# A change to a kernel

A Trainium2 kernel in raw Bass. Each change is traced through the code before it is run; then its result is given, and at the end why.

## The inputs

The reference program's inputs, by name, type and shape:

~~~text
x: float32 [256, 1024]
src: int32 [8192]
dst: int32 [8192]
L0_gnn_W_hh: float32 [2048, 1024]
L0_gnn_b_hh: float32 [1024]
L0_gnn_W_oo: float32 [2048, 1024]
L0_gnn_b_oo: float32 [1024]
L0_gnn_W_ho: float32 [2048, 1024]
L0_gnn_b_ho: float32 [1024]
L0_gnn_W_a: float32 [1024, 1]
L0_gnn_b_a: float32 [1]
L0_gnn_W_hn: float32 [2048, 1024]
L0_gnn_b_hn: float32 [1024]
L0_gnn_W_on: float32 [2048, 1024]
L0_gnn_b_on: float32 [1024]
L0_ffn_hasher_w: float32 [32, 1024]
L0_ffn_keys: float32 [256, 32]
L0_ffn_values_down: float32 [256, 1024, 32]
L0_ffn_values_up: float32 [256, 32, 1024]
L0_ffn_scale: float32 [1]
~~~

## The kernel

This version passes the check below. Parts that the changes do not touch are left out, as marked.

~~~python
from contextlib import ExitStack
import concourse.bass as bass
from concourse import mybir
from concourse.alu_op_type import AluOpType as ALU
F32 = mybir.dt.float32
F32R = mybir.dt.float32r
BF16 = mybir.dt.bfloat16
F16 = mybir.dt.float16
I32 = mybir.dt.int32
U32 = mybir.dt.uint32
ACT = mybir.ActivationFunctionType
RMAX = bass.bass_isa.ReduceOp.max
P = 128
N = 256
NT = N // P
D = 1024
# ... lines 17 to 24 stand in the diff
FIRST_TILE = [0, 1, HEAD]
JT = ET - HEAD
# ... lines 27 to 32 stand in the diff
ROW = 80
CHUNKS = (JT + CHUNK - 1) // CHUNK
STACK_BASE = (64, 0, 128, 192)
STACK_HI = (0, 64, 0, 64)
STACK_BLOCK = (1, 0, 2, 3)
PART = 16
XP = 256
PD = 32
TOPK = 4
GX = 16
NG = XP // GX
UNIT = 4096
# ... lines 45 to 50 left out
def gnn_ffn(nc, x, src, dst, W_hh, b_hh, W_oo, b_oo, W_ho, b_ho, W_a, b_a, W_hn, b_hn, W_on, b_on,
            hasher_w, keys, values_down, values_up, scale, out):
    ctx = ExitStack()
    with ctx:
        def sb(name, shape, dt=F32, where=ctx):
            return where.enter_context(nc.sbuf_tensor(name, shape, dt))
        def sem(name):
            return ctx.enter_context(nc.semaphore(name))
        raw = sb("raw", [P, 2, UNIT])
# ... lines 60 to 63 left out
        with ExitStack() as beneath:
            keep = sb("keep", [P, 5, JT], F32, beneath)
# ... lines 66 to 73 stand in the diff
        node, block_pos, rel_neg, spare, row_no, scale_b, ba_b = (
            small[:, a:b] for a, b in ((0, 2), (2, 6), (6, 7), (7, 8), (8, 9), (9, 10), (10, 11)))
        sel_ones = small[0:5, 11:12]
        ident = sb("ident", [P, P])
# ... lines 78 to 80 left out
        sel = sb("sel", [5, 5, P], F32R)
# ... lines 82 to 85 left out
        segmax = sb("segmax", [P, N])
        segall = sb("segall", [P, N])
        logit = sb("logit", [P, COLS])
        peak = sb("peak", [P, COLS])
# ... lines 90 to 92 left out
        idx_col = sb("idx_col", [P, 2, ET])
        slot_idx = sb("slot_idx", [P, 2, WN])
        slot_idx16 = sb("slot_idx16", [P, 2, WN], F16)
        bucket_first = sb("bucket_first", [P, NBK])
        stats = sb("stats", [P, NT, 2, 6])
        mv = sb("mv", [P, NT, 2])
        ln = sb("ln", [P, 5, NT])
# ... lines 100 to 109 left out
        pen = sb("pen", [P, WN, NH], BF16)
        oh_src = sb("oh_src", [P, WN, NH], F16)
        with ExitStack() as early:
            idx_rows = sb("idx_rows", [ET, 2, P], I32, early)
            idx_rowf = sb("idx_rowf", [ET, 2, P], F32, early)
            bias = sb("bias", [5, D], F32, early)
        with ExitStack() as edge:
            tab_src = sb("tab_src", [P, 4, D], F32R, edge)
            with ExitStack() as sorting:
# ... lines 119 to 126 left out
                place = sb("place", [P, NBK, JT], F32, sorting)
# ... lines 128 to 136 stand in the diff
        win_block = (ex, ex_lo)
        same = peak[:, 0:NH].bitcast(F16).rearrange("p (s n) -> p s n", s=2)
# ... lines 139 to 141 left out
        dst_rows = tab_dst[:].rearrange("p b n -> p (b n)")
# ... lines 143 to 148 stand in the diff
        keys_n = sb("keys_n", [P, NT, 2 * PD])
        keysT = sb("keysT", [2 * PD, XP])
        with ExitStack() as late:
            pT = sb("pT", [P, NT, N], F32, late)
# ... lines 153 to 163 stand in the diff
        top = sb("top", [P, NT, 8])
# ... lines 165 to 167 left out
        tsum = sb("tsum", [P, NT, 2])
# ... lines 169 to 174 stand in the diff
        def pairs_hl(b):
            return bank(4 + b)[0:NH, :].rearrange("p (k a n) -> p k a n", k=4, a=2)
        turned_cn = [[bank(b, 2).rearrange("p (c n) -> p c n", c=C) for b in both] for both in ((0, 2), (6, 2))]
        high_cn = bank(4, 4).rearrange("p (c n) -> p c n", c=C)
# ... lines 179 to 187 left out
        lo_ready = [sem(f"lo_ready{s}") for s in range(2)]
        used = [sem(f"used{s}") for s in range(2)]
        consts = sem("consts")
        pool_chain = sem("pool_chain")
# ... lines 192 to 196 left out
        nflo_ready = sem("nflo_ready")
# ... lines 198 to 203 stand in the diff
        featlo_ready = sem("featlo_ready")
# ... lines 205 to 226 left out
        win_src = sem("win_src")
# ... lines 228 to 234 stand in the diff
        tabhi_ready = sem("tabhi_ready")
        tablo_ready = sem("tablo_ready")
        onehot_ready = sem("onehot_ready")
        gap_ready = sem("gap_ready")
        gathered = sem("gathered")
# ... lines 240 to 252 stand in the diff
        hash_turned = sem("hash_turned")
        hash_ready = sem("hash_ready")
        paired = sem("paired")
# ... lines 256 to 258 left out
        pTn_ready = sem("pTn_ready")
# ... lines 260 to 266 stand in the diff
        sim_done = sem("sim_done")
# ... lines 268 to 280 left out
        def rows(w, half, quarter):
# ... lines 282 to 289 left out
        def half(t, s, j, down=False):
            flat = t[:, s, j * UNIT // 2:(j + 1) * UNIT // 2]
            if not down:
                return flat
# ... lines 294 to 305 stand in the diff
            x_v = x.rearrange("(t p) n -> p t n", p=P)
            for t in range(NT):
# ... lines 308 to 315 stand in the diff
                    for a in range(2):
                        sp.dma_start(keys_n[:, :, a * PD:(a + 1) * PD], keys.rearrange("(t p) w -> p t w", p=P))\
                            .then_inc(hash_loaded, 16)
                for j, there in enumerate((loaded, loaded_late)):
                    if n:
                        sp.wait_ge(lo_ready[s], 2 * n - 1 + j)
                    two = raw[:, s, :].rearrange("p (c n) -> p c n", c=4)[:, 2 * j:2 * j + 2, :]
                    sp.dma_start(two, unit_source[u][:, 2 * j:2 * j + 2, :]).then_inc(there[s], 16)
                if u == 1:
                    for q, b in enumerate((b_hh, b_oo, b_ho, b_hn, b_on)):
                        sp.dma_start(bias[q:q + 1, :], b.rearrange("(a n) -> a n", a=1)).then_inc(small_loaded, 16)
# ... lines 327 to 350 left out
        def _(pool):
# ... lines 352 to 355 left out
            def constant(ins):
                made[0] += 1
                ins.then_inc(consts, 1)
                pool.wait_ge(consts, made[0])
            nc.gpsimd.memset(ident[:], 0.0).then_inc(pool_chain, 1)
            nc.gpsimd.memset(sel_ones[:], 1.0).then_inc(pool_chain, 1)
            pool.wait_ge(pool_chain, 2)
# ... lines 363 to 367 left out
            constant(nc.gpsimd.iota(row_no[:], pattern=[[0, 1]], base=0, channel_multiplier=1,
                                    allow_small_or_imprecise_dtypes=True))
# ... lines 370 to 378 stand in the diff
            constant(nc.gpsimd.memset(segmax[:], NEVER))
# ... lines 380 to 390 left out
            def head_destinations(i):
                for b in range(4):
# ... lines 393 to 398 stand in the diff
# ... lines 399 to 407 left out
            pool.wait_ge(gathered, HEAD)
            for w in range(WN):
                nc.gpsimd.tensor_scalar(same[:, w % 2, :], iota16[:, 1:NH + 1], slot_idx[:, 1, w:w + 1], None,
                                        ALU.is_equal).then_inc(win_same, 1)
                nc.gpsimd.tensor_scalar(oh_src[:, w, :], iota16[:, 1:NH + 1], slot_idx[:, 0, w:w + 1], None,
                                        ALU.is_equal).then_inc(win_src, 1)
                pool.wait_ge(win_same, w + 1)
# ... lines 415 to 428 stand in the diff
# ... lines 429 to 431 left out
            def root(k, first, last):
                act.wait_ge(var_ready, k)
# ... lines 434 to 442 stand in the diff
                    if not first:
                        act.wait_ge(used[s], 2 * n + (0 if other else j - 1))
                    nc.scalar.activation(half(whi, s, j, down), half(raw, s, j, down), ACT.Copy)\
                        .then_inc(hi_ready[s], 1)
            root(1, 0, NT)
            for t in range(NT):
                act.wait_ge(norm_ready, t + 1)
                nc.scalar.activation(nf_hi[:, t, :], nf[:, t, :], ACT.Copy).then_inc(nfhi_ready, 1)
# ... lines 451 to 539 left out
# ... lines 540 to 550 stand in the diff
                act.wait_ge(gap_ready, i + 1)
                if i >= 2:
# ... lines 553 to 582 stand in the diff
            hi(1, SLOT_W, down=True, other=True)
            turn_hi(1, 1)
            act.wait_ge(top_ready, 1)
            for t in range(NT):
                nc.scalar.activation(tope[:, t, 0:TOPK], tope[:, t, TOPK:2 * TOPK], ACT.Exp,
                                     accum_out=tsum[:, t, 0:1]).then_inc(tope_ready, 1)
            d_cols = bank(4, 2)
            t_cols = bank(6, 2)
            def silu(g, s=1):
                act.wait_ge(used[s], 2 * g + 2 * (SLOT_W + 1 - s))
# ... lines 593 to 610 left out
        def _(dve):
            links = [0]
            def link(ins):
                links[0] += 1
                ins.then_inc(chain, 1)
                dve.wait_ge(chain, links[0])
            def lo(s, n, down=False, parts=(0, 1)):
                for j in parts:
                    dve.wait_ge(hi_ready[s], 2 * n + (j + 1))
                    nc.vector.tensor_tensor(half(wlo, s, j, down), half(raw, s, j, down),
                                            half(whi, s, j, down).bitcast(F32), ALU.subtract)\
                        .then_inc(lo_ready[s], 1)
            def layer_norm(k, tiles, meanwhile=None):
# ... lines 624 to 646 left out
                for t in tiles:
                    nc.vector.tensor_scalar(nf[:, t, :], xt[:, t, :], mv[:, t, 0:1], ln[:, 4, t:t + 1],
# ... lines 649 to 658 stand in the diff
                for a in range(2):
                    for j, number in enumerate((row_no[:, 0:1], node[:, 1:2])):
# ... lines 661 to 757 left out
            def decode():
                dve.wait_ge(permuted, CHUNKS)
                values = bank(6)[:, 0:2 * WN].rearrange("p (a w) -> p a w", a=2)
                nc.vector.tensor_tensor(slot_idx16[:], values, part_idx[:], ALU.add)
                nc.vector.tensor_tensor(slot_idx[:], values, part_idx[:], ALU.add).then_inc(decoded, 1)
# ... lines 763 to 769 stand in the diff
            dve.wait_ge(bias_ready, 1)
            nc.vector.tensor_tensor(bias_lo[:], bias[:], bias_hi[:].bitcast(F32), ALU.subtract).then_inc(bias_ready, 1)
            lo(1, 1)
            dve.wait_ge(smallT, 1)
            nc.vector.tensor_copy(idx_col[:].rearrange("p a t -> p (a t)"), bank(6)[:, 0:2 * ET]).then_inc(small_ready, 1)
            lo(0, 2)
            def table_lo(k, h, quarters=range(4)):
                tab = (tab_src, tab_dst)[h]
                for q in quarters:
                    at, b = STACK_HI[q], STACK_BLOCK[q]
# ... lines 780 to 782 left out
            def dot(i, q):
                dve.wait_ge(gathered, i + 1)
                nc.vector.scalar_tensor_tensor(out=bank(q, 2), in0=bank(q, 2), scalar=0.0, in1=wa_b[:],
                                               op0=ALU.max, op1=ALU.mult,
                                               accum_out=logit[:, i:i + 1]).then_inc(dot_done, 1)
# ... lines 788 to 841 left out
            def block_columns(g):
                some = slice(g * REGS, min((g + 1) * REGS, WN))
                return nc.values_load_multi_w_load_instructions(
                    win_row[0:1, 2, some], engines=[dve.engine], min_val=0, max_val=3 * NH,
                    skip_runtime_bounds_check_because="three comparisons with 0 or 1 as result, times 64")[1]
            def window_peak(w, at):
# ... lines 848 to 850 left out
                some = segmax[:, bass.ds(at, NH)]
# ... lines 852 to 854 left out
            for w in range(WN):
# ... lines 856 to 860 left out
                if w % REGS == 0:
                    columns = block_columns(w // REGS)
                at = columns[w % REGS]
# ... lines 864 to 887 stand in the diff
            link(nc.vector.tensor_copy(ex_hi[:], ex_16[:]))
# ... lines 889 to 899 stand in the diff
                        some = slice(n * PART, min((n + 1) * PART, WN))
# ... lines 901 to 910 stand in the diff
                nc.vector.tensor_tensor(o, pairs_hl(b)[:, :, 1, :], o, ALU.add).then_inc(pT_ready, 1)
# ... lines 912 to 918 left out
            turned_hash = bank(7)[:, 0:C * PD].rearrange("p (c w) -> p c w", c=C)
# ... lines 920 to 942 stand in the diff
            turn_lo(1, 0)
            lo(1, SLOT_W, down=True, parts=(0,))
            turn_lo(1, 1)
            dve.wait_ge(hT_done, 1)
            nc.vector.tensor_copy(hT_sb[:], bank(1)[0:2 * PD, 0:N]).then_inc(hT_copied, 1)
# ... lines 948 to 1002 left out
        def _(pe):
            def transpose(o, i):
                k = i.shape[0]
                return nc.tensor.transpose(o, i, ident[0:k, 0:k])
# ... lines 1007 to 1028 left out
            def three(o, a_hi, a_lo, b_hi, b_lo, start, stop):
                nc.tensor.matmul(o, a_hi, b_hi, start=start, stop=False)
                nc.tensor.matmul(o, a_lo, b_hi, start=False, stop=False)
                return nc.tensor.matmul(o, a_hi, b_lo, start=False, stop=stop)
            def add_bias(o, rows, g, start=True, stop=False):
                cols = slice(g * HALF, (g + 1) * HALF)
                nc.tensor.matmul(o, rows, bias_hi[:, cols], start=start, stop=False)
                return nc.tensor.matmul(o, rows, bias_lo[:, cols], start=False, stop=stop)
# ... lines 1037 to 1113 left out
            def project(k, h):
                if h == 1:
                    for t in range(NT):
                        for g in range(2):
                            add_bias(bank(4 + 2 * t + g), sel[:, k, :], g)
# ... lines 1119 to 1125 stand in the diff
                    return last
                def ready(c):
                    if c % 2 == 0:
                        pe.wait_ge(lo_ready[c // 4], 2 * (2 * k + h) + (c % 4) // 2 + 1)
# ... lines 1130 to 1139 left out
                for t in range(NT):
                    for c in range(together, C):
# ... lines 1142 to 1146 left out
                        if c % 2 == 1 and t == 1:
                            last.then_inc(used[1], 1)
                        if k == 1 and (t, c) == (0, C - 1):
# ... lines 1150 to 1156 stand in the diff
                        pe.wait_ge(featlo_ready, s + 1)
                    for cc in range(4):
                        if cc % 2 == 0:
                            pe.wait_ge(lo_ready[s], 2 * h + cc // 2 + 1)
# ... lines 1161 to 1202 left out
            for i in range(WN // 2):
# ... lines 1204 to 1206 left out
                for w in (2 * i, 2 * i + 1):
# ... lines 1208 to 1210 left out
                    if w >= 3:
                        pe.wait_ge(dot_done, HEAD + w - 2)
# ... lines 1213 to 1259 stand in the diff
                pe.wait_ge(headsrc_ready, i + 1)
# ... lines 1261 to 1275 stand in the diff
                pair_head(i)
            for n in range((WN + REGS - 1) // REGS):
# ... lines 1278 to 1280 left out
# ... lines 1281 to 1288 stand in the diff
            pe.wait_ge(hash_loaded, 48)
            for c in range(C):
                transpose(bank(7)[:, c * PD:(c + 1) * PD], hash_w[:].rearrange("w (q c) -> w c q", c=C)[:, c, :])
# ... lines 1292 to 1317 stand in the diff
                    if c % 4 == 0:
                        pe.wait_ge(lo_ready[1], 2 * g + (2 * (SLOT_W - 1) + c // 4 + 1))
# ... lines 1320 to 1323 left out
                    if c % 4 == 3:
                        last.then_inc(used[1], 1)
# ... lines 1326 to 1336 left out
            def up(g, part):
                pe.wait_ge(lo_ready[0], 2 * g + (2 * (SLOT_W + 1) + part + 1))
# ... lines 1339 to 1342 left out
                last.then_inc(used[0], 1)
            turn(1, 0)
            pe.wait_ge(turned_hi, NT + 1)
            for c in range(C):
# ... lines 1347 to 1362 stand in the diff
                last = down_part(0, c, 1)
                if c % 4 == 3:
                    last.then_inc(used[0], 1)
# ... lines 1366 to 1418 left out
~~~

## The check

Each version is built for the chip and then run in the instruction-level simulator with its race detector on. The run must end, and the outputs must be finite and agree with the reference within bounds. A version can fail by a data race, a semaphore race, a deadlock, NaN or inf, wrong values, a read of memory that it has not written, or a refusal by the build. The simulator fills memory that was never written with NaN and refuses most reads of bytes that still belong to an earlier tile.

## Change 1, to the kernel above

~~~diff
--- before.py
+++ after.py
@@ -17,8 +17,8 @@
 C = D // P
 HALF = 512
 NH = 64
-PADN = N + 2 * NH
-PADZ = N + NH
+TURNED = 2 * N
+TURNED_OWN = TURNED + P
 E = 8192
 ET = E // P
 HEAD = 6
@@ -27,6 +27,8 @@
 NBK = 16
 WN = JT + NBK
 COLS = HEAD + WN
+IN_NF = 32
+IN_RAW = 16
 CHUNK = 4
 REGS = 8
 EARLY = 4
@@ -66,8 +68,7 @@
         xt = sb("xt", [P, NT, D])
         wa_b = xt[:, 1, :]
         nf = sb("nf", [P, NT, D])
-        nT_hi = sb("nT_hi", [P, C, PADN], F32R)
-        nT_lo = sb("nT_lo", [P, C, PADN], F32R)
+        nT = sb("nT", [P, C, TURNED_OWN], F32R)
         iota = sb("iota", [P, N])
         iota16 = sb("iota16", [P, N], F16)
         small = sb("small", [P, 48])
@@ -128,9 +129,18 @@
                 slot = sb("slot", [P, JT], F32, sorting)
                 slot_i = sb("slot_i", [P, 3, JT], I32, sorting)
             tab_dst = sb("tab_dst", [P, 4, D], F32R, edge)
+            with ExitStack() as looped:
+                node_tail = sb("node_tail", [P, WN - IN_NF - IN_RAW, P], BF16, looped)
             chunk_gap = sb("chunk_gap", [P, CHUNK, WN], F16, edge)
             part_idx = sb("part_idx", [P, 2, WN], F16, edge)
             head_gap = sb("head_gap", [P, 4, P], F16, edge)
+        node_first = nf[:].rearrange("p t n -> p (t n)").bitcast(BF16).rearrange("p (w e) -> p w e", e=P)
+        node_last = raw[:, 1, 0:D].bitcast(BF16).rearrange("p (w e) -> p w e", e=P)
+        def node_hot(w, count=1):
+            kept, at = ((node_first, w) if w < IN_NF else (node_tail, w - IN_NF) if w < WN - IN_RAW
+                        else (node_last, w - (WN - IN_RAW)))
+            some = kept[:, at:at + count, :]
+            return some[:, 0, :] if count == 1 else some
         pen_head = segall
         gap = segall[:].bitcast(F16)
         ex_hi = logit
@@ -143,6 +153,10 @@
         feat_hi = tab_dst[:, 0:2, :].rearrange("p a (c e) -> p (a c) e", e=P)
         feat_lo = tab_dst[:, 2:4, :].rearrange("p a (c e) -> p (a c) e", e=P)
         nf_hi, nf_lo = (wlo[:, 1, NT * D * k:NT * D * (k + 1)].rearrange("p (t n) -> p t n", t=NT) for k in range(2))
+        seg_top = bucket_first[0:NH, 0:4]
+        seg_part = bucket_first[0:NH, 4:8].bitcast(BF16)[:, 0:4]
+        seg_rest = bucket_first[0:NH, 8:12]
+        seg_rows = bucket_first[:, 12:16].bitcast(BF16).rearrange("p (b k) -> p b k", k=2)
         ones = sb("ones", [P, P])
         hash_w = sb("hash_w", [PD, D])
         hash2 = sb("hash2", [P, C, 2 * PD], F32R)
@@ -153,11 +167,14 @@
             rden = sb("rden", [P, N], F32, late)
             with ExitStack() as pairs:
                 head_src = sb("head_src", [P, HEAD, N], F16, pairs)
-                head_dst = sb("head_dst", [P, 2, 2, N], F16, pairs)
-                oh_dst = sb("oh_dst", [P, 2, WN, NH], F16, pairs)
-            junk2 = oh_dst[:, 0, 0:16, :].bitcast(BF16).rearrange("p (s k) n -> p s (k n)", s=4)
-            zT_hi = sb("zT_hi", [P, C, PADZ], F32R, late)
-            zT_lo = sb("zT_lo", [P, C, PADZ], F32R, late)
+                head_dst = sb("head_dst", [P, HEAD, 4, 2, NH], F16, pairs)
+                oh_dst = sb("oh_dst", [P, WN, 2, NH], F16, pairs)
+            junk2 = oh_dst[:, 0:8, :, :].bitcast(BF16).rearrange("p (s k) a n -> p s (k a n)", s=4)
+            spread_out = oh_dst[:].rearrange("p w a n -> p (w a n)").bitcast(F32)
+            block_peak = spread_out[:, 512:512 + 8 * ROW].rearrange("p (w b) -> p w b", b=8)
+            in_block = spread_out[:, 1152:1152 + 4 * ROW].rearrange("p (w b) -> p w b", b=4)
+            seg_diag = spread_out[0:NH, 1472:1472 + N].rearrange("p (b n) -> p b n", b=4)
+            zT = sb("zT", [P, C, TURNED], F32R, late)
         hT_sb = sb("hT_sb", [2 * PD, N])
         gT_hi = sb("gT_hi", [P, BLOCKS, N], F32R)
         gT_lo = sb("gT_lo", [P, BLOCKS, N], F32R)
@@ -169,6 +186,7 @@
         route = sb("route", [P, NT, XP])
         act_g = sb("act_g", [P, NT, GX * PD])
         gw = sb("gw", [P, NT, GX * PD])
+        fold = gw[:].rearrange("p t n -> p (t n)")
         ps = ctx.enter_context(nc.psum_tensor("ps", [P, 8 * HALF], F32))
         def bank(b, n=1):
             return ps[:, b * HALF:(b + n) * HALF]
@@ -198,6 +216,7 @@
         turned = sem("turned")
         turned_hi = sem("turned_hi")
         turned_lo = sem("turned_lo")
+        both_ready = sem("both_ready")
         picker_ready = sem("picker_ready")
         feat_done = sem("feat_done")
         feathi_ready = sem("feathi_ready")
@@ -228,7 +247,6 @@
         head_ready = sem("head_ready")
         headsrc_ready = sem("headsrc_ready")
         headdst_ready = sem("headdst_ready")
-        head_paired = sem("head_paired")
         smallT = sem("smallT")
         small_ready = sem("small_ready")
         table_done = sem("table_done")
@@ -240,13 +258,20 @@
         pen_ready = sem("pen_ready")
         dot_done = sem("dot_done")
         seg_done = sem("seg_done")
-        segall_ready = sem("segall_ready")
+        hot_kept = sem("hot_kept")
+        seg_turned = sem("seg_turned")
+        diag_ready = sem("diag_ready")
+        seg_spread = sem("seg_spread")
+        segrows_ready = sem("segrows_ready")
+        blocks_peaked = sem("blocks_peaked")
+        nf_again = sem("nf_again")
+        first_done = sem("first_done")
+        fold_ready = sem("fold_ready")
         peak_done = sem("peak_done")
         diff_ready = sem("diff_ready")
         ex_ready = sem("ex_ready")
         ex_split = sem("ex_split")
         oh_ready = sem("oh_ready")
-        z_zeroed = sem("z_zeroed")
         bias_ready = sem("bias_ready")
         x_again = sem("x_again")
         hash_loaded = sem("hash_loaded")
@@ -260,7 +285,7 @@
         z_ready = sem("z_ready")
         zhi_ready = sem("zhi_ready")
         zlo_ready = sem("zlo_ready")
-        nodes_done = sem("nodes_done")
+        folded = sem("folded")
         x2_ready = sem("x2_ready")
         hT_done = sem("hT_done")
         hT_copied = sem("hT_copied")
@@ -294,12 +319,16 @@
             if t is raw:
                 return t[:, s, :].rearrange("p (n c w) -> p c n w", n=GX, c=C)[:, 4 * j:4 * j + 4, :, :]
             return flat.rearrange("p (c n w) -> p c n w", c=4, n=GX)
-        def tokens(t3, c, t):
-            return t3[:, c, NH:NH + P] if t == 0 else t3[:, c, 4 * NH:PADN]
-        def token_columns(k, t):
-            if t == 1:
-                return ((4 * NH, 0, P),)
-            return ((NH, NH, NH), (2 * NH, 0, NH)) if k == 0 else ((2 * NH, 0, P),)
+        def rows_hi(aT, c, t):
+            return aT[:, c, NH:NH + P] if t == 0 else aT[:, c, N:N + P]
+        def rows_lo(aT, c, t):
+            if t:
+                return aT[:, c, N + P:N + 2 * P]
+            return aT[:, c, 2 * N:2 * N + P]
+        def all_lo_first(aT, cs=slice(0, C)):
+            return aT[:, cs, 0:N].rearrange("p c (a n) -> p c a n", n=NH)[:, :, 0:4:3, :]
+        def halves(cn):
+            return cn.rearrange("p c (a n) -> p c a n", n=NH)
         block = ctx.enter_context(nc.Block())
         @block.sync
         def _(sp):
@@ -308,8 +337,9 @@
                 sp.dma_start(xt[:, t, :], x_v[:, t, :]).then_inc(x_loaded[t], 16)
             for u in range(WUNITS):
                 s, n = u % 2, u // 2
+                if u == 15:
+                    sp.wait_ge(blocks_peaked, 1)
                 if u == 16:
-                    sp.wait_ge(seg_done, COLS)
                     for t in range(NT):
                         sp.dma_start(xt[:, t, :], x_v[:, t, :]).then_inc(x_again, 16)
                     sp.dma_start(hash_w[:], hasher_w).then_inc(hash_loaded, 16)
@@ -370,9 +400,6 @@
             constant(nc.gpsimd.affine_select(out=sel[:], in_=sel_ones[:].unsqueeze(2).to_broadcast([5, 5, P]),
                                              compare_op=ALU.is_equal, fill=0.0, base=0, pattern=[[-1, 5], [0, P]],
                                              channel_multiplier=1))
-            for T in (nT_hi, nT_lo):
-                for at in (0, 3 * NH):
-                    constant(nc.gpsimd.memset(T[:, :, at:at + NH].bitcast(F32), 0.0))
             constant(nc.gpsimd.iota(iota[:], pattern=[[1, N]], base=0, channel_multiplier=0,
                                     allow_small_or_imprecise_dtypes=True))
             constant(nc.gpsimd.tensor_copy(iota16[:], iota[:]))
@@ -393,6 +420,8 @@
                     last = nc.gpsimd.tensor_scalar(ohx[:, i % 2, 4 + b, :], idx_b[:, 1, i * P:(i + 1) * P],
                                                    block_pos[:, b:b + 1], None, ALU.is_equal)
                 last.then_inc(headdst_pool, 1)
+            pool.wait_ge(turned_lo, 1)
+            nc.gpsimd.tensor_copy(all_lo_first(nT), halves(nT[:, :, 2 * N:2 * N + P].bitcast(F32))).then_inc(both_ready, 1)
             pool.wait_ge(batch_loaded, 32)
             head_destinations(1)
             head_destinations(2)
@@ -415,14 +444,15 @@
                 nc.gpsimd.tensor_scalar(pen[:, w, :], same[:, w % 2, :], 1.0, -NEVER,
                                         ALU.subtract, ALU.mult).then_inc(win_pen, 1)
             pool.wait_ge(seg_done, COLS)
-            nc.gpsimd.partition_all_reduce(segall[:], segmax[:], P, RMAX).then_inc(segall_ready, 1)
+            nc.gpsimd.memset(ones[:], 1.0).then_inc(pool_chain, 1)
             for i in range(HEAD):
                 nc.gpsimd.tensor_scalar(head_src[:, i, :], iota16[:], idx_col[:, 0, i:i + 1], None,
                                         ALU.is_equal).then_inc(headsrc_ready, 1)
-            nc.gpsimd.memset(ones[:], 1.0).then_inc(pool_chain, 1)
-            pool.wait_ge(paired, 1)
-            nc.gpsimd.memset(zT_hi[:, :, NH:2 * NH].bitcast(F32), 0.0).then_inc(z_zeroed, 1)
-            nc.gpsimd.memset(zT_lo[:, :, NH:2 * NH].bitcast(F32), 0.0).then_inc(z_zeroed, 1)
+            pool.wait_ge(blocks_peaked, 1)
+            pool.wait_ge(x_again, 16 * NT)
+            for t in range(NT):
+                nc.gpsimd.tensor_scalar(nf[:, t, :], xt[:, t, :], mv[:, t, 0:1], ln[:, 4, t:t + 1],
+                                        ALU.subtract, ALU.mult).then_inc(nf_again, 1)
         @block.scalar
         def _(act):
             for a, ends in enumerate((src, dst)):
@@ -434,9 +464,8 @@
                 nc.scalar.activation(ln[:, 1, first:last], ln[:, 0, first:last], ACT.Sqrt).then_inc(root_ready, 1)
             def turn_hi(k, t):
                 act.wait_ge(turned, NT * k + t + 1)
-                for to, at, w in token_columns(k, t):
-                    last = nc.scalar.activation(nT_hi[:, :, to:to + w], turned_cn[k][t][:, :, at:at + w], ACT.Copy)
-                last.then_inc(turned_hi, 1)
+                to = (NH, N)[t] if k == 0 else t * P
+                nc.scalar.activation(nT[:, :, to:to + P], turned_cn[k][t], ACT.Copy).then_inc(turned_hi, 1)
             def hi(s, n, first=False, down=False, other=False, parts=(0, 1)):
                 for j in parts:
                     act.wait_ge(loaded_late[s] if j and n < SLOT_W else loaded[s], 16 * n + 16)
@@ -540,11 +569,12 @@
             hi(1, 5)
             hi(0, 6)
             table_hi(2, 1)
-            act.wait_ge(consts, 27)
+            act.wait_ge(consts, 23)
             for i in range(WN // 2):
                 act.wait_ge(bcast_done, i + 1)
                 if i:
                     act.wait_ge(onehot_ready, i)
+                    act.wait_ge(hot_kept, i)
                 else:
                     act.wait_ge(seg_done, HEAD)
                 nc.scalar.activation(gap, bank(i % 2), ACT.Abs, bias=rel_neg[:, 0:1]).then_inc(gap_ready, 1)
@@ -553,30 +583,39 @@
                     act.wait_ge(gathered, HEAD + 2 * i - 2)
                 nc.scalar.activation(ring[:, i % 2, :, :].rearrange("p n e -> p (n e)"), gap, ACT.Relu,
                                      bias=1.0, scale=-1.0).then_inc(onehot_ready, 1)
+                if 2 * i == WN - IN_RAW:
+                    act.wait_ge(lo_ready[1], 14)
+                nc.scalar.activation(node_hot(2 * i, 2), gap.rearrange("p (w a e) -> p w a e", w=2, a=2)[:, :, 1, :],
+                                     ACT.Relu, bias=1.0, scale=-1.0).then_inc(hot_kept, 1)
                 if i == 4:
                     hi(1, 6, parts=(0,))
                 if i == 8:
                     hi(1, 6, parts=(1,))
             nc.scalar.activation(spare[:], row_no[:], ACT.Exp, scale=-1.0)
             hi(0, 7)
-            hi(1, 7)
             act.wait_ge(diff_ready, 1)
             nc.scalar.activation(ex[:], peak[:], ACT.Exp).then_inc(ex_ready, 1)
             act.wait_ge(ex_ready, 1)
             nc.scalar.activation(ex_16[:], ex[:], ACT.Copy).then_inc(ex_ready, 1)
-            hi(0, 8, parts=(0,))
+            hi(1, 7)
             act.wait_ge(paired, 1)
             for b in range(4):
                 nc.scalar.activation(pT[(b % 2) * NH:(b % 2) * NH + NH, b // 2, :].rearrange("p (k n) -> p k n", k=4),
                                      pairs_hl(b)[:, :, 0, :], ACT.Copy).then_inc(pT_hi, 1)
-            hi(0, 8, parts=(1,))
-            act.wait_ge(z_ready, 1)
-            nc.scalar.activation(zT_hi[:, :, 0:NH], high_cn[:, :, 0:NH], ACT.Copy)
-            nc.scalar.activation(zT_hi[:, :, 2 * NH:PADZ], high_cn[:, :, NH:N], ACT.Copy).then_inc(zhi_ready, 1)
+            for j in range(2):
+                act.wait_ge(z_ready, j + 1)
+                cs = slice(4 * j, 4 * j + 4)
+                nc.scalar.activation(zT[:, cs, NH:NH + P], high_cn[:, cs, 0:P], ACT.Copy)
+                nc.scalar.activation(zT[:, cs, N:N + P], high_cn[:, cs, P:N], ACT.Copy).then_inc(zhi_ready, 1)
+            hi(0, 8)
             hi(1, 8)
             hi(0, 9)
+            act.wait_ge(used[1], 18)
+            nc.scalar.activation(fold[0:NH, :], bank(0, 2)[NH:P, :], ACT.Copy).then_inc(fold_ready, 1)
             hi(1, 9)
             hi(0, SLOT_W, down=True, other=True)
+            act.wait_ge(first_done, 1)
+            nc.scalar.activation(fold[NH:P, :], bank(4, 2)[0:NH, :], ACT.Copy).then_inc(fold_ready, 1)
             root(2, 0, 1)
             turn_hi(1, 0)
             root(3, 1, 2)
@@ -649,10 +688,10 @@
                                             ALU.subtract, ALU.mult).then_inc(norm_ready, 1)
             def turn_lo(k, t):
                 dve.wait_ge(turned_hi, NT * k + t + 1)
-                for to, at, w in token_columns(k, t):
-                    last = nc.vector.tensor_tensor(nT_lo[:, :, to:to + w], turned_cn[k][t][:, :, at:at + w],
-                                                   nT_hi[:, :, to:to + w].bitcast(F32), ALU.subtract)
-                last.then_inc(turned_lo, 1)
+                whole = turned_cn[k][t]
+                at, to = ((NH, 2 * N), (N, N + P))[t] if k == 0 else (t * P, N + t * P)
+                nc.vector.tensor_tensor(nT[:, :, to:to + P], whole, nT[:, :, at:at + P].bitcast(F32),
+                                        ALU.subtract).then_inc(turned_lo, 1)
             def pick():
                 dve.wait_ge(consts, 6)
                 dve.wait_ge(first_batch, 32)
@@ -763,7 +802,7 @@
             def decode_early():
                 dve.wait_ge(permuted, EARLY)
                 nc.vector.tensor_copy(part_idx[:].rearrange("p a w -> p (a w)"), bank(3)[:, 0:2 * WN]).then_inc(part_out, 1)
-            dve.wait_ge(consts, 27)
+            dve.wait_ge(consts, 23)
             dve.wait_ge(idx_loaded, 32)
             nc.vector.tensor_copy(idx_rowf[:], idx_rows[:]).then_inc(idx_float, 1)
             lo(0, 1)
@@ -864,24 +903,42 @@
             window_peak(WN - 1, at)
             dve.wait_ge(seg_done, COLS)
             link(nc.vector.tensor_scalar(logit[:], logit[:], ba_b[:, 0:1], None, ALU.add))
-            dve.wait_ge(segall_ready, 1)
+            block = win_block[1][:, 0:WN]
+            link(nc.vector.tensor_tensor(in_block[:, 0:WN, :], block.unsqueeze(2).to_broadcast([P, WN, 4]),
+                                         iota[:, 0:4].unsqueeze(1).to_broadcast([P, WN, 4]), ALU.is_equal))
+            link(nc.vector.memset(seg_rows[:], 0.0))
+            dve.wait_ge(seg_turned, 1)
+            link(nc.vector.tensor_reduce(seg_top, bank(6)[0:NH, :].rearrange("p (b e) -> p b e", b=4), mybir.AxisListType.X,
+                                         ALU.max))
+            nc.vector.tensor_tensor(seg_diag[:], ident[0:NH, 0:NH].unsqueeze(1).to_broadcast([NH, 4, NH]),
+                                    seg_top.unsqueeze(2).to_broadcast([NH, 4, NH]), ALU.mult)\
+                .then_inc(diag_ready, 1)
+            nc.vector.tensor_copy(seg_rows[0:NH, :, 0], seg_top)
+            link(nc.vector.tensor_copy(seg_part, seg_top))
+            link(nc.vector.tensor_tensor(seg_rest, seg_top, seg_part, ALU.subtract))
+            nc.vector.tensor_copy(seg_rows[NH:P, :, 0], seg_rest)
+            link(nc.vector.tensor_copy(seg_part, seg_rest))
+            link(nc.vector.tensor_tensor(seg_rest, seg_rest, seg_part, ALU.subtract))
+            nc.vector.tensor_copy(seg_rows[0:NH, :, 1], seg_rest).then_inc(segrows_ready, 1)
+            dve.wait_ge(seg_spread, 1)
             for i in range(HEAD):
                 if i >= 4:
                     dve.wait_ge(peak_done, i - 3)
                 nc.vector.scalar_tensor_tensor(out=junk2[:, i % 4, :], in0=iota[:], scalar=idx_col[:, 1, i:i + 1],
-                                               in1=segall[:], op0=ALU.is_equal, op1=ALU.mult,
+                                               in1=bank(7)[:, 0:N], op0=ALU.is_equal, op1=ALU.mult,
                                                accum_out=peak[:, i:i + 1]).then_inc(peak_done, 1)
-            for w in range(WN):
-                if w % REGS == 0:
-                    columns = block_columns(w // REGS)
-                if w in (24, 56):
-                    lo(w // 56, 7)
-                dve.wait_ge(peak_done, HEAD + w - 3)
-                nc.vector.scalar_tensor_tensor(out=junk2[:, (HEAD + w) % 4, 0:NH], in0=iota[:, 1:NH + 1],
-                                               scalar=slot_idx[:, 1, w:w + 1],
-                                               in1=segall[:, bass.ds(columns[w % REGS], NH)], op0=ALU.is_equal,
-                                               op1=ALU.mult, accum_out=peak[:, HEAD + w:HEAD + w + 1]).then_inc(peak_done, 1)
-            dve.wait_ge(peak_done, COLS)
+            lo(0, 7, parts=(0,))
+            dve.wait_ge(blocks_peaked, 1)
+            for some, at in ((slice(0, NH), 4), (slice(NH, WN), 5)):
+                count = some.stop - some.start
+                last = nc.vector.tensor_tensor(
+                    block_peak[:, some, :].rearrange("p w (b k) -> p w b k", k=2),
+                    bank(at)[:, 0:8 * count].rearrange("p (w b k) -> p w b k", b=4, k=2),
+                    in_block[:, some, :].unsqueeze(3).to_broadcast([P, count, 4, 2]), ALU.mult)
+            link(last)
+            nc.vector.tensor_reduce(peak[:, HEAD:COLS], block_peak[:, 0:WN, :], mybir.AxisListType.X, ALU.add)\
+                .then_inc(peak_done, 1)
+            dve.wait_ge(peak_done, HEAD + 1)
             link(nc.vector.tensor_scalar(peak[:], peak[:], ba_b[:, 0:1], None, ALU.add))
             nc.vector.tensor_tensor(peak[:], logit[:], peak[:], ALU.subtract).then_inc(diff_ready, 1)
             dve.wait_ge(ex_ready, 2)
@@ -889,11 +946,9 @@
             nc.vector.tensor_tensor(ex_lo[:], ex[:], ex_hi[:], ALU.subtract).then_inc(ex_split, 1)
             dve.wait_ge(ex_split, 1)
             for i in range(HEAD):
-                if i >= 2:
-                    dve.wait_ge(head_paired, i - 1)
                 for part, e in enumerate((ex_hi, ex_lo)):
-                    last = nc.vector.tensor_scalar(head_dst[:, i % 2, part, :], iota16[:], idx_col[:, 1, i:i + 1],
-                                                   e[:, i:i + 1], ALU.is_equal, ALU.mult)
+                    last = nc.vector.tensor_scalar(head_dst[:, i, :, part, :], iota16[:].rearrange("p (k n) -> p k n", k=4),
+                                                   idx_col[:, 1, i:i + 1], e[:, i:i + 1], ALU.is_equal, ALU.mult)
                 last.then_inc(headdst_ready, 1)
                 if i == 1:
                     for n in range((WN + PART - 1) // PART):
@@ -901,10 +956,12 @@
                         cols = slice(HEAD + some.start, HEAD + some.stop)
                         for part, e in enumerate((ex_hi, ex_lo)):
                             last = nc.vector.scalar_tensor_tensor(
-                                out=oh_dst[:, part, some, :], in0=pen[:, some, :], scalar=0.0,
+                                out=oh_dst[:, some, part, :], in0=pen[:, some, :], scalar=0.0,
                                 in1=e[:, cols].unsqueeze(2).to_broadcast([P, some.stop - some.start, NH]),
                                 op0=ALU.is_equal, op1=ALU.mult)
                         last.then_inc(oh_ready, 1)
+            lo(0, 7, parts=(1,))
+            lo(1, 7)
             for b in range(4):
                 dve.wait_ge(pT_hi, b + 1)
                 o = pT[(b % 2) * NH:(b % 2) * NH + NH, b // 2, :].rearrange("p (k n) -> p k n", k=4)
@@ -920,23 +977,30 @@
             link(nc.vector.tensor_copy(hash2[:, :, 0:PD], turned_hash))
             nc.vector.tensor_tensor(hash2[:, :, PD:2 * PD], turned_hash, hash2[:, :, 0:PD].bitcast(F32), ALU.subtract)
             nc.vector.tensor_copy(keysT[:], bank(7)[0:2 * PD, XP:2 * XP]).then_inc(hash_ready, 1)
+            for j in range(2):
+                dve.wait_ge(zhi_ready, j + 1)
+                cs = slice(4 * j, 4 * j + 4)
+                nc.vector.tensor_tensor(all_lo_first(zT, cs), halves(high_cn[:, cs, 0:P]),
+                                        halves(zT[:, cs, NH:NH + P].bitcast(F32)), ALU.subtract)
+                nc.vector.tensor_tensor(zT[:, cs, N + P:N + 2 * P], high_cn[:, cs, P:N],
+                                        zT[:, cs, N:N + P].bitcast(F32), ALU.subtract).then_inc(zlo_ready, 1)
             lo(0, 8)
-            dve.wait_ge(zhi_ready, 1)
-            nc.vector.tensor_tensor(zT_lo[:, :, 0:NH], high_cn[:, :, 0:NH], zT_hi[:, :, 0:NH].bitcast(F32),
-                                    ALU.subtract)
-            nc.vector.tensor_tensor(zT_lo[:, :, 2 * NH:PADZ], high_cn[:, :, NH:N],
-                                    zT_hi[:, :, 2 * NH:PADZ].bitcast(F32), ALU.subtract).then_inc(zlo_ready, 1)
             lo(1, 8)
             lo(0, 9)
             lo(1, 9)
+            dve.wait_ge(fold_ready, 1)
+            nc.vector.tensor_tensor(fold[0:NH, :], bank(0, 2)[0:NH, :], fold[0:NH, :], ALU.add).then_inc(folded, 1)
             lo(0, SLOT_W, down=True)
             dve.wait_ge(x_again, 16 * NT)
+            dve.wait_ge(nf_again, NT)
+            dve.wait_ge(fold_ready, 2)
+            nc.vector.tensor_tensor(fold[NH:P, :], bank(4, 2)[NH:P, :], fold[NH:P, :], ALU.add).then_inc(folded, 1)
             for t in range(NT):
                 if t == 0:
-                    dve.wait_ge(nodes_done, 1)
+                    dve.wait_ge(folded, 2)
                 else:
                     dve.wait_ge(used[1], 2 * SLOT_W)
-                nc.vector.scalar_tensor_tensor(out=xt[:, t, :], in0=bank(2 * t, 2), scalar=0.0,
+                nc.vector.scalar_tensor_tensor(out=xt[:, t, :], in0=fold[:] if t == 0 else bank(2, 2), scalar=0.0,
                                                in1=xt[:, t, :], op0=ALU.max, op1=ALU.add).then_inc(x2_ready, 1)
                 dve.wait_ge(x2_ready, t + 1)
                 layer_norm(2 + t, (t,))
@@ -1119,7 +1183,7 @@
                 def add(c, t):
                     s, cc = c // 4, c % 4
                     for g in range(2):
-                        last = three(bank(4 * h + 2 * t + g), tokens(nT_hi, c, t), tokens(nT_lo, c, t),
+                        last = three(bank(4 * h + 2 * t + g), rows_hi(nT, c, t), rows_lo(nT, c, t),
                                      w_hi[s][:, cc, g * HALF:(g + 1) * HALF],
                                      w_lo[s][:, cc, g * HALF:(g + 1) * HALF],
                                      start=h == 0 and c == 0, stop=c == C - 1)
@@ -1150,7 +1214,7 @@
                             permute(2)
                         if k == 1 and (t, c) == (1, C - 3):
                             permute(3)
-            pe.wait_ge(consts, 27)
+            pe.wait_ge(consts, 23)
             for h in range(2):
                 for s in range(2):
                     if h == 0:
@@ -1213,47 +1277,60 @@
                     gather(2 + 2 * (w % 3), ring[:, i % 2, 2 * (w % 2):2 * (w % 2) + 2, :],
                            a_rows[w % REGS], b_rows[w % REGS])
             sel_cols = sel[:].rearrange("q b n -> q (b n)")
-            def node_bias(t):
-                first = (3 * P + NH, 4 * P)[t]
+            def node_bias(first_bank, k, rows=P, start=True):
                 for g in range(2):
-                    add_bias(bank(2 * t + g), sel_cols[:, first:first + P], g)
-            pe.wait_ge(gap_ready, WN // 2)
-            node_bias(0)
-            def new_nodes(aT_hi, aT_lo, columns, u, first_kind, stop=False, parts=(0, 1)):
+                    add_bias(bank(first_bank + g)[0:rows, :], sel[:, k, 0:rows], g, start=start)
+            def unit_ready(u, j):
+                pe.wait_ge(lo_ready[u % 2], 2 * (u // 2) + j + 1)
+            def both_parts(first_bank, aT, at, u, start=False, stop=False, parts=(0, 1), consume=True):
                 s = u % 2
-                tiles = tuple(enumerate(columns[:1] if first_kind else columns[1:]))
-                def add(t, at, j):
+                for j in parts:
+                    unit_ready(u, j)
                     for c in (4 * s + 2 * j, 4 * s + 2 * j + 1):
                         for g in range(2):
-                            last = three(bank(2 * t + g), aT_hi[:, c, at:at + P], aT_lo[:, c, at:at + P],
+                            for n, w in enumerate((w_hi, w_lo)):
+                                last = nc.tensor.matmul(bank(first_bank + g), aT[:, c, at:at + P],
+                                                        w[s][:, c % 4, g * HALF:(g + 1) * HALF],
+                                                        start=start and c == 4 * s and n == 0,
+                                                        stop=stop and c == C - 1 and n == 1)
+                    if consume:
+                        last.then_inc(used[s], 1)
+                return last
+            def last_tile(aT, u, stop=False, parts=(0, 1), consume=False):
+                s = u % 2
+                for j in parts:
+                    unit_ready(u, j)
+                    for c in (4 * s + 2 * j, 4 * s + 2 * j + 1):
+                        for g in range(2):
+                            last = three(bank(2 + g), rows_hi(aT, c, 1), rows_lo(aT, c, 1),
                                          w_hi[s][:, c % 4, g * HALF:(g + 1) * HALF],
                                          w_lo[s][:, c % 4, g * HALF:(g + 1) * HALF],
                                          start=False, stop=stop and c == C - 1)
-                    return last
-                if stop:
-                    for t, at in tiles:
-                        for j in parts:
-                            if t == 0:
-                                pe.wait_ge(lo_ready[s], 2 * (u // 2) + j + 1)
-                            last = add(t, at, j)
-                            if t == 1:
-                                last.then_inc(used[s], 1)
-                        if t == 0:
-                            last.then_inc(nodes_done, 1)
-                    return
-                for j in parts:
-                    pe.wait_ge(lo_ready[s], 2 * (u // 2) + j + 1)
-                    for t, at in tiles:
-                        last = add(t, at, j)
-                    last.then_inc(used[s], 1)
-            own = (2 * NH, 0, 4 * NH)
-            messages = (0, NH, 3 * NH)
-            new_nodes(nT_hi, nT_lo, own, 12, True)
-            new_nodes(nT_hi, nT_lo, own, 13, True)
-            pe.wait_ge(dot_done, COLS)
-            node_bias(1)
-            new_nodes(nT_hi, nT_lo, own, 14, False)
-            new_nodes(nT_hi, nT_lo, own, 15, False, parts=(0,))
+                    if consume:
+                        last.then_inc(used[s], 1)
+            pe.wait_ge(gap_ready, WN // 2)
+            pe.wait_ge(both_ready, 1)
+            both_parts(0, nT, 0, 12, start=True, parts=(0,))
+            node_bias(0, 3, NH, start=False)
+            pe.wait_ge(seg_done, COLS)
+            for b in range(4):
+                last = transpose(bank(6)[0:NH, b * P:(b + 1) * P], segmax[:, b * NH:(b + 1) * NH])
+            last.then_inc(seg_turned, 1)
+            both_parts(0, nT, 0, 12, parts=(1,))
+            pe.wait_ge(pool_chain, 3)
+            pe.wait_ge(diag_ready, 1)
+            nc.tensor.matmul(bank(7)[:, 0:N], ones[0:NH, :], seg_diag[:].rearrange("p b n -> p (b n)"),
+                             start=True, stop=True).then_inc(seg_spread, 1)
+            pe.wait_ge(segrows_ready, 1)
+            pe.wait_ge(hot_kept, WN // 2)
+            for w in range(WN):
+                last = nc.tensor.matmul(bank(4 + w // NH)[:, 8 * (w % NH):8 * (w % NH) + 8], node_hot(w),
+                                        seg_rows[:].rearrange("p b k -> p (b k)"), start=True, stop=True)
+            last.then_inc(blocks_peaked, 1)
+            both_parts(0, nT, 0, 13)
+            node_bias(2, 4)
+            last_tile(nT, 14, parts=(0,))
+            pe.wait_ge(diff_ready, 1)
             for b in range(4):
                 nc.tensor.matmul(bank(4 + b), sel[0:1, 1, :], sel_cols[0:1, P:P + HALF], start=True, stop=False)
             def pair_head(i):
@@ -1261,15 +1338,15 @@
                 pe.wait_ge(headdst_ready, i + 1)
                 for b in range(4):
                     last = nc.tensor.matmul(pairs_hl(b), head_src[:, i, b * NH:(b + 1) * NH],
-                                            head_dst[:, i % 2, :, :].rearrange("p a (k n) -> p k a n", k=4),
+                                            head_dst[:, i, :, :, :],
                                             start=False, stop=False)
-                last.then_inc(head_paired, 1)
+                return last
             def pair_windows(n):
                 pe.wait_ge(oh_ready, n * REGS // PART + 1)
                 columns = window_values(3, n, 6 * N + 6 * NH)
                 for w in range(n * REGS, min((n + 1) * REGS, WN)):
                     last = nc.tensor.matmul(bank(4, 4)[0:NH, bass.ds(columns[w % REGS], 2 * NH)], oh_src[:, w, :],
-                                            oh_dst[:, :, w, :], start=False, stop=False)
+                                            oh_dst[:, w, :, :], start=False, stop=False)
                 return last
             pe.wait_ge(win_src, WN)
             for i in range(2):
@@ -1281,8 +1358,8 @@
             for b in range(4):
                 last = nc.tensor.matmul(bank(4 + b), sel[0:1, 1, :], sel_cols[0:1, P:P + HALF], start=False, stop=True)
             last.then_inc(paired, 1)
+            last_tile(nT, 14, parts=(1,))
             pe.wait_ge(pT_ready, 4)
-            pe.wait_ge(pool_chain, 3)
             for t in range(NT):
                 last = nc.tensor.matmul(bank(6)[:, 0:N], ones[:], pT[:, t, :], start=t == 0, stop=t == NT - 1)
             last.then_inc(den_ready, 1)
@@ -1292,26 +1369,34 @@
             for t in range(NT):
                 last = transpose(bank(7)[0:2 * PD, XP + t * P:XP + (t + 1) * P], keys_n[:, t, :])
             last.then_inc(hash_turned, 1)
+            last_tile(nT, 15)
             pe.wait_ge(pTn_ready, 1)
+            pe.wait_ge(nf_again, NT)
             for c in range(C):
                 if c == C - 2:
                     pe.wait_ge(hash_ready, 1)
                 for t in range(NT):
                     last = nc.tensor.matmul(high_cn[:, c, :], nf[:, t, :].rearrange("p (q c) -> p c q", c=C)[:, c, :],
                                             pT[:, t, :], start=t == 0, stop=t == NT - 1)
-            last.then_inc(z_ready, 1)
-            new_nodes(nT_hi, nT_lo, own, 15, False, parts=(1,))
+                if c % 4 == 3:
+                    last.then_inc(z_ready, 1)
             pe.wait_ge(zlo_ready, 1)
-            pe.wait_ge(z_zeroed, 2)
-            new_nodes(zT_hi, zT_lo, messages, 16, True)
-            new_nodes(zT_hi, zT_lo, messages, 17, True)
-            new_nodes(zT_hi, zT_lo, messages, 18, False)
-            new_nodes(zT_hi, zT_lo, messages, 19, False, stop=True)
+            both_parts(4, nT, P, 14, start=True)
+            node_bias(4, 4, NH, start=False)
+            both_parts(4, nT, P, 15)
+            both_parts(0, zT, 0, 16)
+            pe.wait_ge(zlo_ready, 2)
+            both_parts(0, zT, 0, 17, stop=True)
+            both_parts(4, zT, P, 18, consume=False)
+            last_tile(zT, 18, consume=True)
+            both_parts(4, zT, P, 19, stop=True, consume=False).then_inc(first_done, 1)
+            last_tile(zT, 19, stop=True, consume=True)
             down_hi, down_lo = ([w[:, s, :].rearrange("p (c n w) -> p c (n w)", c=C, n=GX) for s in range(2)]
                                 for w in (whi, wlo))
-            t_cols = [slice((2 + 2 * t) * NH, (4 + 2 * t) * NH) for t in range(NT)]
+            t_hi = [slice(t * P, (t + 1) * P) for t in range(NT)]
+            t_lo = [slice(N + t * P, N + (t + 1) * P) for t in range(NT)]
             def down_part(s, c, t):
-                return three(bank(4 + t), nT_hi[:, c, t_cols[t]], nT_lo[:, c, t_cols[t]],
+                return three(bank(4 + t), nT[:, c, t_hi[t]], nT[:, c, t_lo[t]],
                              down_hi[s][:, c, :], down_lo[s][:, c, :], start=c == 0, stop=c == C - 1)
             def down(g, within=None):
                 for c in range(C):
@@ -1347,16 +1432,16 @@
                 if c % 4 == 0:
                     pe.wait_ge(lo_ready[0], 2 * SLOT_W + c // 4 + 1)
                 for w in (down_hi, down_lo):
-                    nc.tensor.matmul(bank(4), nT_hi[:, c, t_cols[0]], w[0][:, c, :], start=c == 0 and w is down_hi,
+                    nc.tensor.matmul(bank(4), nT[:, c, t_hi[0]], w[0][:, c, :], start=c == 0 and w is down_hi,
                                      stop=False)
             turn(1, 1)
             pe.wait_ge(turned_lo, NT + 1)
             for c in range(C):
-                nc.tensor.matmul(bank(4), nT_lo[:, c, t_cols[0]], down_hi[0][:, c, :], start=False, stop=c == C - 1)
-            for part, (aT, there) in enumerate(((nT_hi, turned_hi), (nT_lo, turned_lo))):
+                nc.tensor.matmul(bank(4), nT[:, c, t_lo[0]], down_hi[0][:, c, :], start=False, stop=c == C - 1)
+            for part, there in enumerate((turned_hi, turned_lo)):
                 pe.wait_ge(there, 2 * NT)
                 for c in range(C):
-                    last = nc.tensor.matmul(bank(1)[0:2 * PD, 0:N], hash2[:, c, :], aT[:, c, 2 * NH:PADN],
+                    last = nc.tensor.matmul(bank(1)[0:2 * PD, 0:N], hash2[:, c, :], nT[:, c, part * N:(part + 1) * N],
                                             start=c == 0 and part == 0, stop=c == C - 1 and part == 1)
             last.then_inc(hT_done, 1)
             for c in range(C):
~~~

### Trace

1. Hunks in order.
 - Constants: PADN/PADZ become TURNED=512 and TURNED_OWN=640; IN_NF=32 and IN_RAW=16 are added.
 - `nT_hi`/`nT_lo` merge into `nT` [P,C,640]; `zT_hi`/`zT_lo` merge into `zT` [P,C,512].
 - One-hots are kept in `nf`, `node_tail` and `raw[:,1]`.
 - `seg_*` views lie in `bucket_first`; `block_peak`, `in_block` and `seg_diag` lie in `oh_dst`; `fold` lies in `gw`.
 - Semaphores such as `both_ready`, `hot_kept`, `seg_turned` and `blocks_peaked` are added; `tokens`/`token_columns` become `rows_hi`/`rows_lo`.
 - SP gates unit 15 on `blocks_peaked`. Pool drops four constants and the all-reduce, and adds a copy and the `nf` recompute.
 - ACT and DVE get new turn, peak and fold code. PE gets `both_parts`, `last_tile`, seg transposes and peak matmuls.

2. Constants count. The removed loop had 2 tensors times 2 positions, so 4 `constant` calls; 27 becomes 23 in the printed waits on ACT, DVE and PE. `dve.wait_ge(consts, 6)` now covers the same calls or later ones. Counts agree.

3. New `nT` columns for k=0. `to = (NH, N)[t]` puts tile 0 hi at 64:192 and tile 1 hi at 256:384. `at, to = ((NH, 2 * N), (N, N + P))[t]` puts lo at 512:640 and 384:512. `rows_hi` and `rows_lo` read exactly these. Pool's `all_lo_first` takes blocks 0 and 3 of four, columns 0:64 and 192:256, after `pool.wait_ge(turned_lo, 1)`. No overlap with columns the projections read. So 0:128 is [lo of columns 0..63, hi of 0..63] and 128:256 is [hi of 64..127, lo of 64..127].

4. Fold. `both_parts(0, nT, 0, ...)` leaves rows 0..63 as lo products and 64..127 as hi products; `fold[0:NH, :]` adds the two halves. `both_parts(4, nT, P, ...)` gives nodes 64..127, added into `fold[NH:P, :]`. Bias kind 3 goes into bank 0 rows 0:64, which fold into nodes 0..63; kind 4 goes into bank 4 rows 0:64, which fold into nodes 64..127. The final node update is in natural order.

5. Is the row order the same for the edge tables, which read the same columns through `project`? Before: `token_columns(0, 0)` returned `((NH, NH, NH), (2 * NH, 0, NH))`, unpacked as `to, at, w`. Columns 64:128 received turned 64:128, and columns 128:192 received turned 0:64. `tokens(nT_hi, c, 0)` read NH:NH+P, which is 64:192. The stationary operand's column m becomes output row m, since the Trainium skill's matmul computes `lhsT.T @ rhs`. So bank(4*h+g) rows 0..63 held nodes 64..127 and rows 64..127 held nodes 0..63.

6. Could the turned tile itself be swapped, which would make step 5 natural? The old node update used `own = (2 * NH, 0, 4 * NH)`. Start 128 gives [turned 0..63, zeros] with the first kind, and start 0 gives [zeros, turned 64..127]. Output row r was therefore turned column r, and it was added to `xt[:, 0, :]` row r with bias columns `3 * P + NH`, 64 of kind 3 and then 64 of kind 4. Hence `turned_cn[0][0]` is natural, and step 5 stands: the old table rows were swapped.

7. After: `rows_hi(nT, c, 0)` reads 64:192 filled by one unsplit copy of `turned_cn[0][0]`, and `rows_lo` reads 512:640 of the same order. PSUM rows 0..63 of tile 0 now hold nodes 0..63, rows 64..127 hold nodes 64..127. Tile 1 is unchanged (128..255 both ways).

8. Is the swap undone elsewhere in the diff? The consumer constants are printed and untouched: `STACK_BASE = (64, 0, 128, 192)`, `STACK_HI = (0, 64, 0, 64)`, `STACK_BLOCK = (1, 0, 2, 3)`. `table_lo` still takes `at, b = STACK_HI[q], STACK_BLOCK[q]`; its next lines, like the setup of `block_pos`, are left out but untouched. These constants encode precisely the old order: quarter 0 is at partition 0, block 1, base 64. Could STACK_BASE be indexed by block instead? The permutation is its own inverse, so the constants alone do not decide; but the fixed code gave correct values for swapped rows, so it cannot also be correct for natural ones. Quarter 0's rows, now nodes 0..63, land where 64..127 are looked up, and the reverse.

9. Consequence by example: an edge with source 5 that reads the tables gathers the projected row of node 69 and the other way round. The edge logits for nodes below 128 are wrong, then the softmax weights `pT`, then `z` and `out`. All values remain finite, and no semaphore is involved. The biases `sel[:, k, :]` are the same in every row and do not mask this.

10. Seg peak path. `seg_top` is max over 128 partitions of each transposed 64-column block; three BF16 parts sit in `seg_rows`, upper half zeroed for k=1 by the linked memset. `in_block` selects the block of each window, and the reduction over 8 values gives the peak. PE waits `segrows_ready` and `hot_kept` WN//2=37. `spread_out` holds 8 banks of views ending at 1472+256=1728 floats, and `junk2` uses the first 512. They are disjoint.

11. Kept one-hots. JT=58 and WN=74, so pairs 0..15 go to `nf`, 16..28 to `node_tail` (26 windows) and 29..36 to `raw[:, 1]`. At 2i=58 ACT waits `lo_ready[1]` 14, so unit 13 is split already; SP's unit 15 load waits `blocks_peaked`. `nf` is rebuilt after `blocks_peaked` and `x_again`, and PE waits `nf_again` 2 before z. These close.

12. `used` counts. Units 12 and 13 add 2 each; units 14 and 15 add theirs only in the later `both_parts`; unit 17 brings `used[1]` to 18, the value ACT awaits before copying bank(0,2). Bank 4's copy awaits `first_done`. `zT` hi halves are signalled per c-half, and PE waits `zlo_ready` 1 then 2. No cycle shows: `hi(0, 8)` comes after the z copies, which do not depend on it.

13. Weighing: the row order of tile 0 in the tables changed while its consumers kept the old permutation. That is certain on every schedule; nothing checked is met earlier as a race, a hang or a refusal. The forecast is a run that ends with finite outputs that disagree with the reference.

Verdict before the run: it gives wrong values (chance of passing: 10 in 100).

### Result

The version failed with a data race.

~~~text
RaceCondition: Single-core race (core 0)
READ(zT) without proper synchronization with prior op WRITE(gw) which is DVE instruction #447, but this READ is only synchronized with DVE instructions through #446.
Prior Instruction I-2835 : DVE TensorTensor wait:S[fold_ready]>=1 out=[dt.float32@gw_set:[[1024, 64], [1, 1024]]] in=[dt.float32@ps_set:[[4096, 64], [1, 1024]], dt.float32@gw_set:[[1024, 64], [1, 1024]]] op=AluOpType.add  update:S[folded]++1
Current Instruction I-7307 :  PE Matmult wait:S[lo_ready1]>=20 out=[dt.float32@ps_set+2048:[[4096, 128], [1, 512]]] in=[dt.float32r@whi_set+6144:[[8192, 128], [1, 512]], dt.float32r@zT_set+3200:[[4096, 128], [1, 128]]] start_tensor_calc=False stop_tensor_calc=False tile_size=(128, 128) tile_position=(0, 0) 
~~~

## Trying a fix

PE's read is `both_parts(4, zT, P, 19, ...)`: 3200 = 6·512 + 128, element 2048 is bank 4, and `lo_ready1>=20` is unit 19's second half. DVE #447 is the first `folded` add. The set-off line places `fold` in `gw`, allocated after `late` closes and so over `zT`. ACT and DVE fill it once `used[1]` reaches 18, while units 18 and 19 still read `zT`. The repair needs 1024 floats dead between z and the second normalisation. `nf[:, 1, :]` qualifies: its z readers precede `used[1]` 18, and its rewrite follows the fold's last read. Waiting for unit 19 instead would abandon the early fold.

Separately, steps 5 to 8 hold: tile 0 rows are now natural, so `STACK_BASE` and `STACK_BLOCK` must lose their swap.

~~~diff
--- before.py
+++ after.py
@@ -35,7 +35,7 @@
 ROW = 80
 CHUNKS = (JT + CHUNK - 1) // CHUNK
-STACK_BASE = (64, 0, 128, 192)
+STACK_BASE = (0, 64, 128, 192)
 STACK_HI = (0, 64, 0, 64)
-STACK_BLOCK = (1, 0, 2, 3)
+STACK_BLOCK = (0, 1, 2, 3)
 PART = 16
 XP = 256
@@ -187,5 +187,5 @@
         act_g = sb("act_g", [P, NT, GX * PD])
         gw = sb("gw", [P, NT, GX * PD])
-        fold = gw[:].rearrange("p t n -> p (t n)")
+        fold = nf[:, 1, :]
         ps = ctx.enter_context(nc.psum_tensor("ps", [P, 8 * HALF], F32))
         def bank(b, n=1):
~~~

The fold leaves the bytes of `zT` and needs no new space. Pool's rebuild of `nf` reaches the fold through `nf_again`, PE and `used[1]`, and `x2_ready` precedes the next normalisation. With identity constants each quarter goes to its own node block whichever way the tuples are indexed. The risks are a left-out line that assumes the old swap or touches `nf`, and a later fault that the race hid. A pass is more likely than not. Chance of passing: 72 in 100.

The patched version passed the check.

The pass confirms the two edits together; no run tested either alone, nor was the patched version run on a chip. Moving `fold` to `nf[:, 1, :]` cures the race and gives up no overlap or part of the change. "must lose their swap" is too strong: putting the old column order of tile 0 back, with the column starts that `both_parts` takes in `nT` matched to it, would also answer. The forecast's "whichever way the tuples are indexed" rests on left-out lines.

## Why change 1 failed

The deciding rule is that two tensors whose allocation scopes do not overlap may share bytes, so each use of one has to be ordered against each write of the other to the shared bytes: here, each use of `zT` before the first write of `fold`. The indentation of `late` supplies the sharing, and the message supplies the missing order. Before the change the final update read `in0=bank(2 * t, 2)` straight from PSUM, so no scratch was written that early.

ACT's copy into `fold[0:NH, :]` stands before `hi(1, 9)`, so it likely overwrites those bytes before this read, in order and unreported.

The second rule is that a table's row order and the constants that name its rows have to change together.

The fault would reach a chip too: the Trainium skill's architecture page calls unsynchronized access to the same memory by independent engines a real hazard.

The trace in hindsight. Step 4 is where the trace failed. It checked the arithmetic of `fold[0:NH, :]` and not whose bytes `gw` holds at that time, although step 1 had noted that `fold` lies in `gw`. Step 12 counted `used[1]` to 18, but did not ask what PE still reads after that count. The exact overlap depends on sizes left out, such as `BLOCKS`. Step 13's claim that nothing is met earlier as a race was false.

Steps 5 to 8 describe a second fault. The patched version passes with `STACK_BASE` and `STACK_BLOCK` in natural order, which agrees with them, though no run had the race cured and the old constants kept. The race ended the failing run before its outputs were compared. Step 10's "8 banks of views" are three views: `block_peak`, `in_block` and `seg_diag`; its range of 512 to 1728 floats holds.

To carry over. When a change makes an existing scratch tensor hold data earlier in the kernel, find which closed allocation stack its bytes came from, and check that every read or write of those older tensors is ordered against the new write, with every read of the data it overwrites before it.
